# A change to a kernel

A Trainium2 kernel in raw Bass. Each change is traced through the code before it is run; then its result is given, and at the end why.

## The inputs

From the reference program:

~~~python
kernel_name = 'mk_gps_d1_gnn_r16_cf8a9a'
~~~

The reference program's inputs, by name, type and shape:

~~~text
x: float32 [6250, 256]
src: int32 [100000]
dst: int32 [100000]
L0_gnn_W1: float32 [256, 256]
L0_gnn_b1: float32 [256]
L0_gnn_W2: float32 [256, 256]
L0_gnn_b2: float32 [256]
L0_mix_Wq: float32 [256, 256]
L0_mix_Wkv: float32 [512, 256]
L0_mix_Wproj: float32 [256, 256]
L0_mix_bproj: float32 [256]
L0_ffn_Wr: float32 [256, 8]
L0_ffn_br: float32 [8]
L0_ffn_ln_g: float32 [8, 256]
L0_ffn_ln_b: float32 [8, 256]
L0_ffn_W1: float32 [8, 256, 1024]
L0_ffn_b1: float32 [8, 1024]
L0_ffn_W2: float32 [8, 1024, 256]
L0_ffn_b2: float32 [8, 256]
~~~

## The kernel

This version passes the check below. Parts that the changes do not touch are left out, as marked.

~~~python
import concourse.bass as bass
from concourse import mybir
from contextlib import ExitStack
F32 = mybir.dt.float32
F32R = mybir.dt.float32r
I32 = mybir.dt.int32
U16 = mybir.dt.uint16
BF16 = mybir.dt.bfloat16
ALU = mybir.AluOpType
ACT = mybir.ActivationFunctionType
AX = mybir.AxisListType
DVE_ENGINE, PE_ENGINE, SP_ENGINE = mybir.EngineType.DVE, mybir.EngineType.PE, mybir.EngineType.SP
P = 128
N, D, E = 6250, 256, 100000
NT = -(-N // P)
TAIL = N - (NT - 1) * P
ET = -(-E // P)
EPAD = ET * P - E
PAD_DST = 1 << 14
SPI = 17
STEPS = NT * SPI
assert STEPS >= ET + NT - 1
DX = D + 4
CODE = 1 << 13
assert CODE + NT * P < 0x7F80
BLOCKS = NT + STEPS - (ET + NT - 1)
PAIRS = -(-NT // 2)
assert BLOCKS >= 2 * PAIRS + 2
SG = -(-STEPS // P)
ROWS, SELS, FOUR = 32, 12, 4
LOADED = 4
TURN = 16
BEHIND, FREED_AT = 16, 8
assert ROWS > BEHIND and ROWS & (ROWS - 1) == 0 and PAD_DST + NT < 1 << 16 and BLOCKS * D < 1 << 16 and ET < 1 << 16
HEADS, HD = 8, 32
NX, HID = 8, 1024
KC = D // P
HC = HID // P
TS = 256
FT = (2 * N + NX * (TS - 1)) // TS
SC = FT * TS // P
DUMP = FT * TS
FAR = 1 << 13
assert N <= FAR
WIDE = KC * HID + HC * D
O_W2 = KC * HID
SPLIT = 2 * -(-NX * WIDE // (2 * NT))
SMALL = HC + 2 * KC + D
O_B1 = 0
O_G = O_B1 + HC
O_B = O_G + KC
O_B2 = O_B + KC
SP_P, SP_W = 125, 800
assert SP_P * SP_W == E
XCH = 7
XIN = NT // XCH
assert NT % XCH == 0
WEIGHTS_AT = 9
LN_EPS = 1e-5
DEN_MIN = 1e-6
AHEAD = 6
PSB = 4
assert AHEAD >= PSB + 2 and SELS == 3 * FOUR and STEPS <= SG * P - FOUR
def gps_layer(nc, x, src, dst, wqkv, wproj, bproj, gw1, gb1, gw2, gb2, wr, br, wide, vectors, out):
    whole = ExitStack()
    sems = {}
    def sem(name):
        if name not in sems:
            sems[name] = nc.alloc_semaphore(name=name)
        return sems[name]
    def retire(*kept):
        done = [n for n in sems if n not in kept]
        nc.clear_and_free_semaphores([sems.pop(n) for n in done])
        for n in done:
            tallies.pop(n, None)
        nc.all_engine_barrier()
    def dram(name, shape, dt):
        return nc.dram_tensor(name, shape, dt, kind="Internal").ap()
    def sb(ctx, name, shape, dt=F32):
        return ctx.enter_context(nc.sbuf_tensor(name, shape, dt))
    def banks(ctx, n):
        return [ctx.enter_context(nc.psum_tensor(f"{ctx_name[0]}_bank{i}", [P, 512], F32)) for i in range(n)]
    ctx_name = ["p"]
    tallies = {}
    def link(eng, s, ins):
        tallies[s] = tallies.get(s, 0) + 1
        ins.then_inc(sem(s), 1)
        eng.wait_ge(sem(s), tallies[s])
    e_dst = dram("edges_dst", [ET * P, 1], I32)
    e_src = dram("edges_src", [ET * P, 1], I32)
    tab_d = dram("step_words", [3, SG * P, 2], U16)
    table = [dram(f"rows_layer{i}", [n * P, D], F32) for i, n in enumerate((NT, 2 * PAIRS))]
    rows_x = dram("rows_x", [1 + NT * P, DX], F32)
    w_hi = dram("w_hi", [P, NT * SPLIT], F32)
    w_lo = dram("w_lo", [P, NT * SPLIT], F32)
    e_dst_rows = e_dst.rearrange("(t p) o -> t (p o)", p=P)
    e_src_rows = e_src.rearrange("(t p) o -> t (p o)", p=P)
    def by_turn(eng, body):
        body(0, 0, True)
        body(1, 1, True)
        with eng.Fori(1, NT // 2) as n:
            body(n * 2, 0, False)
            body(n * 2 + 1, 1, False)
        body(NT - 1, 0, False)
    with whole, nc.allow_non_contiguous_dma("a few columns of one word"):
        node = sb(whole, "node", [P, BLOCKS, D])
        ident = sb(whole, "ident", [P, P])
        ones = sb(whole, "ones", [P, P])
        dis = sb(whole, "dis", [P, BLOCKS])
        valid = sb(whole, "valid", [P, NT])
        w_qkv = sb(whole, "w_qkv", [P, KC, 3 * D])
        w_proj = sb(whole, "w_proj", [P, KC, D])
        w_g = [sb(whole, f"w_g{i}", [P, KC, D]) for i in range(2)]
        b_g = [sb(whole, f"b_g{i}", [P, D]) for i in range(2)]
        b_proj = sb(whole, "b_proj", [P, D])
        w_r = sb(whole, "w_r", [P, KC, NX])
        b_r = sb(whole, "b_r", [P, NX])
        slot_row = sb(whole, "slot_row", [P, SC], I32)
        slot_sum = sb(whole, "slot_sum", [P, SC], I32)
        slot_pick = sb(whole, "slot_pick", [P, SC, 2])
        which_i = sb(whole, "which_i", [1, FT], I32)
        acc_ctx = ExitStack()
        acc = sb(acc_ctx, "acc", [P, BLOCKS * D])
        accv = acc[:, :].rearrange("p (t d) -> p t d", d=D)
        xnv = acc[:, 0:NT * DX].rearrange("p (t d) -> p t d", d=DX)
        steps_ctx = ExitStack()
        iota_n = sb(steps_ctx, "iota_n", [P, P])
        dloc = sb(steps_ctx, "dloc", [P, SG * P])
        srcs = sb(steps_ctx, "srcs", [P, ET], I32)
        words = sb(steps_ctx, "words", [3, SG * P, 2], U16)
        ctx_q = sb(steps_ctx, "ctx_q", [P, KC, D])
        ks_h = sb(steps_ctx, "ks_h", [P, KC, HEADS])
        hmask = sb(steps_ctx, "hmask", [P, KC, HEADS])
        zero = sb(steps_ctx, "zero", [P, D])
        rstd0 = sb(steps_ctx, "rstd0", [P, NT])
        nmr0 = sb(steps_ctx, "nmr0", [P, NT])
        GP = (STEPS - 1) // 4
        assert GP * 4 >= ET + NT - 1
        pre_ctx = ExitStack()
        first = sb(pre_ctx, "first", [P, SG], I32)
        tile_no = sb(pre_ctx, "tile_no", [P, SG])
        s_no = sb(pre_ctx, "s_no", [P, SG])
        iota_s = sb(pre_ctx, "iota_s", [P, SG * P])
        s_no2 = sb(pre_ctx, "s_no2", [P, 2, 4])
        iota_k = sb(pre_ctx, "iota_k", [P, NT])
        ident_b = sb(pre_ctx, "ident_b", [P, P], BF16)
        ones_b = sb(pre_ctx, "ones_b", [P, 1], BF16)
        def first_of_tiles(eng, edges, name):
            mid = edges[P * P:P * P * (SG - 1)].rearrange("(g p w) -> p g w", p=P, w=P)
            end = (ET - 1) * P
            eng.dma_start(first[1:P, 0:1], edges[P:P * P].rearrange("(p w) -> p w", w=P)[:, 0:1]).then_inc(sem(name), 16)
            eng.dma_start(first[:, 1:SG - 1, None], mid[:, :, 0:1]).then_inc(sem(name), 16)
            eng.dma_start(first[0:ET - 1 - (SG - 1) * P, SG - 1:SG],
                          edges[(SG - 1) * P * P:end].rearrange("(p w) -> p w", w=P)[:, 0:1]).then_inc(sem(name), 16)
            eng.dma_start(first[ET - 1 - (SG - 1) * P:ET - (SG - 1) * P, SG - 1:SG],
                          edges[end:end + 1].rearrange("(p w) -> p w", w=1)).then_inc(sem(name), 16)
        with ExitStack() as ph:
            ctx_name[0] = "order"
            d_pm = sb(ph, "d_pm", [SP_P, SP_W + 1], I32)
            s_pm = sb(ph, "s_pm", [SP_P, SP_W], I32)
            b_i = sb(ph, "b_i", [SP_P, SP_W + 1], I32)
            b_f = sb(ph, "b_f", [SP_P, SP_W + 1])
            mask = sb(ph, "mask", [SP_P, SP_W])
            scan = sb(ph, "scan", [SP_P, SP_W])
            onesr = sb(ph, "onesr", [SP_P, SP_W])
            rank = sb(ph, "rank", [SP_P, SP_W])
            rank_i = sb(ph, "rank_i", [SP_P, SP_W], I32)
            tri = sb(ph, "tri", [P, P])
            bcur = sb(ph, "bcur", [SP_P, 1])
            base = sb(ph, "base", [SP_P, 1])
            shift = sb(ph, "shift", [SP_P, 1])
            viol = sb(ph, "viol", [SP_P, 1])
            flag = sb(ph, "flag", [1, 1], I32)
            padd = sb(ph, "padd", [1, EPAD], I32)
            pads = sb(ph, "pads", [1, EPAD], I32)
            ps = banks(ph, 2)
            with nc.Block() as block:
                @block.sync
                def _(sp):
                    sp.dma_start(d_pm[:, 0:SP_W], dst.rearrange("(p w) -> p w", w=SP_W)).then_inc(sem("dpm"), 16)
                    sp.wait_ge(sem("edge_mem"), 4)
                    with nc.allow_non_contiguous_dma("one word per row of edges"):
                        sp.dma_start(d_pm[0:SP_P - 1, SP_W:SP_W + 1],
# ... lines 184 to 250 left out
                def _(v):
# ... lines 252 to 263 left out
                    v.wait_ge(sem("viol_sum"), 1)
                    v.tensor_scalar(flag[:, :], ps[0][0:1, 0:1], 1.0, None, ALU.min).then_inc(sem("flag"), 1)
                    v.wait_ge(sem("flag"), 1)
                    unordered = v.value_load(flag[0:1, 0:1], min_val=0, max_val=1)
                    with v.If(unordered > 0):
                        link(v, "ord2", v.tensor_scalar(b_f[:, :], b_i[:, :], float(NT - 1), None, ALU.min))
                        link(v, "ord2", v.memset(bcur[:, :], 0.0))
                        link(v, "ord2", v.memset(base[:, :], -1.0))
# ... lines 272 to 292 left out
                def _(t):
                    t.wait_ge(sem("consts"), 15)
                    t.wait_ge(sem("viol"), 1)
                    t.matmul(ps[0][0:1, 0:1], viol[:, :], ones[0:SP_P, 0:1], start=True, stop=True).then_inc(sem("viol_sum"), 1)
                    t.wait_ge(sem("flag"), 1)
                    unordered = t.value_load(flag[0:1, 0:1], min_val=0, max_val=1)
                    with t.If(unordered > 0):
                        with t.Fori(0, NT) as b:
                            t.wait_ge(sem("ord_tot"), b + 1)
                            t.matmul(ps[0][0:SP_P, 0:1], tri[0:SP_P, 0:SP_P], viol[:, :], start=True, stop=True)
                            t.matmul(ps[1][0:SP_P, 0:1], ones[0:SP_P, 0:SP_P], viol[:, :], start=True, stop=True).then_inc(sem("ord_sum"), 1)
        LO, HI = 32, P // 32
        CNT_P = (P, GP - P)
        SCOL = HI * 4
        with ExitStack() as ph:
# ... lines 308 to 310 left out
            before = sb(ph, "before", [P, SG, SG * P], BF16)
# ... lines 312 to 317 left out
            rows_f = sb(ph, "rows_f", [P, SG, P])
            z_i = sb(ph, "z_i", [P, STEPS - 1], I32)
            hi_i = sb(ph, "hi_i0", [P, STEPS - 1], I32)
            lo_b = sb(ph, "lo_b", [P, STEPS - 1], BF16)
            hi_b = sb(ph, "hi_b", [P, STEPS - 1], BF16)
            hi_hot = sb(ph, "hi_hot", [P, HI, STEPS - 1], BF16)
            lo_flat = acc[:, :].bitcast(BF16)
            lo_hot = lo_flat.rearrange("p (l s) -> p l s", l=LO)
# ... lines 326 to 337 left out
            ps = ph.enter_context(nc.psum_tensor("prep_ps", [P, 8 * 512], F32))
# ... lines 339 to 341 left out
            ROW_COLS = ((0, 4 * P), (4 * P, SG * P))
            SCALE_V, SCALE_A = (0, 2, 4, 6), (1, 3, 5)
            def count_out(eng, c, lo, hi, op):
                eng.wait_ge(sem("counted"), c + 1)
                op(cnt_s[:, :, lo:hi], ps[:, lo * SCOL:hi * SCOL].rearrange("q (p c) -> q c p", c=SCOL)
                   ).then_inc(sem(f"cnt_{c}"), 1)
            with nc.Block() as block:
# ... lines 349 to 380 left out
                def _(pool):
                    pool.wait_ge(sem("copy_d"), 32)
                    for g in range(SG):
                        pool.wait_ge(sem("t_i"), g + 1)
                        at = bass.IndirectOffsetOnAxis(ap=t_i[:, g:g + 1], axis=0)
                        pool.indirect_dma_start(rows_i[:, 0, g, :], None, e_dst_rows, at).then_inc(sem("rows_d"), 16)
                    pool.wait_ge(sem("counted"), 2)
                    pool.memset(acc[:, NT * D:BLOCKS * D], 0.0).then_inc(sem("acc_tail"), 1)
                @block.vector
                def _(v):
                    v.wait_ge(sem("first"), 64)
                    v.wait_ge(sem("prep_c"), 4)
                    link(v, "prp", v.tensor_scalar(tb_i[:, :], first[:, :], 7, None, ALU.arith_shift_right))
                    link(v, "prp", v.scalar_tensor_tensor(tb[:, :], tb_i[:, :], float(NT - 1), tile_no[:, :], ALU.min, ALU.add))
                    def tiles_before(g):
                        lo = max(g - 1, 0) * P
                        v.tensor_scalar(before[:, g, lo:SG * P], iota_s[:, lo:SG * P], tb[:, g:g + 1], None,
                                        ALU.is_ge).then_inc(sem("before"), 1)
# ... lines 399 to 421 left out
                    def means(lo, hi):
                        for c in range(lo, hi):
                            v.wait_ge(sem(f"x_in{c}"), 16)
                            if c == XIN - 1:
                                v.wait_ge(sem("x_last"), 16)
                            for t in range(c * XCH, (c + 1) * XCH):
                                v.bn_stats(stat[:, t, :], node[:, t, :]).then_inc(sem("stat"), 1)
                    means(0, 2)
                    v.wait_ge(sem("rows_d"), SG * 16)
                    for g in range(SG):
                        v.tensor_scalar(rows_b[:, g, :], rows_i[:, 0, g, :], b_128[:, g:g + 1], float(P),
                                        ALU.subtract, ALU.min).then_inc(sem("rows_b"), 1)
                    for j, (lo, hi) in enumerate(((0, 4 * P), (4 * P, STEPS - 1))):
                        v.wait_ge(sem("rows_t"), j + 1)
                        v.tensor_copy(z_i[:, lo:hi], ps_dst[:, lo:hi]).then_inc(sem("z_i"), 1)
# ... lines 437 to 473 left out
                    v.wait_ge(sem("by"), 2)
                    for c in range(XIN):
                        for k in SCALE_V:
                            i = c * XCH + k
                            v.tensor_scalar(accv[:, i, :], node[:, i, :], by_x[:, i:i + 1], by_1[:, i:i + 1], ALU.mult, ALU.add
                                            ).then_inc(sem("scaled_v"), 1)
                @block.tensor
                def _(t):
                    for s in range(SG):
                        t.wait_ge(sem("before"), s + 1)
                        for g in range(s + 1):
                            ins = t.matmul(ps_tiles[:, s:s + 1], before[:, g, s * P:(s + 1) * P], ones_b[:, :],
                                           start=(g == 0), stop=(g == s))
                        ins.then_inc(sem("tiles"), 1)
                    for c, n in enumerate(CNT_P):
                        for q in range(4):
                            s = q * GP + c * P
                            last = min((s + n - 1) // P, SG - 1)
                            for g in range(last + 1):
                                ins = t.matmul(ps_tiles2[0:n, 4 * c + q:4 * c + q + 1], before[:, g, s:s + n], ones_b[:, :],
                                               start=(g == 0), stop=(g == last))
                    ins.then_inc(sem("tiles2"), 1)
                    t.wait_ge(sem("b_s"), 1)
                    for g in range(SG):
                        t.wait_ge(sem("rows_b"), g + 1)
                        ins = t.matmul(ps_dst[:, g * P:(g + 1) * P], rows_b[:, g, :], ident_b[:, :], start=True, stop=True)
                        if g % 4 == 3 or g == SG - 1:
                            ins.then_inc(sem("rows_t"), 1)
                    t.wait_ge(sem("rows_f"), 2)
                    for g in range(SG):
                        n = min(P, ET - g * P)
                        ins = t.transpose(ps_src[:, g * P:g * P + n], rows_f[0:n, g, :], ident[0:n, 0:n])
                        if g % 4 == 3 or g == SG - 1:
                            ins.then_inc(sem("rows_t"), 1)
                    t.wait_ge(sem("dloc"), 2)
                    t.wait_ge(sem("srcs"), 2)
                    t.wait_ge(sem("hots"), LO + HI)
                    for p in range(GP):
                        ins = t.matmul(ps[:, p * SCOL:(p + 1) * SCOL], lo_flat[:, p:LO * (STEPS - 1):GP],
                                       hi_flat[:, p:HI * (STEPS - 1):GP], start=True, stop=True)
                        if p == P - 1 or p == GP - 1:
                            ins.then_inc(sem("counted"), 1)
                    t.wait_ge(sem("b_s2"), 2)
                    for c, n in enumerate(CNT_P):
                        t.wait_ge(sem(f"cnt_{c}"), 2)
                        for g in range(4):
                            for h in range(HI):
                                ins = t.matmul(ps_tp[c][0:n, g * P + h * LO:g * P + (h + 1) * LO],
                                               cnt_s[:, h * 4 + g, c * P:c * P + n], ident_b[:, g:P:4], start=True, stop=True)
                        ins.then_inc(sem("cnt_tp"), 1)
                    t.wait_ge(sem("bind"), 2)
                    for c, n in enumerate(CNT_P):
                        t.wait_ge(sem("cnt_t"), c + 1)
                        for g in range(4):
                            ins = t.matmul(ps_deg, cnt_t[0:n, c, g, :], bind[0:n, c, g, :],
                                           start=(c == 0 and g == 0), stop=(c == 1 and g == 3))
                    ins.then_inc(sem("deg"), 1)
                @block.scalar
                def _(a):
                    for c in range(XIN):
                        n = XCH - (c == XIN - 1)
                        a.dma_start(node[:, c * XCH:c * XCH + n, :],
                                    x[c * XCH * P:(c * XCH + n) * P, :].rearrange("(t p) d -> p t d", p=P)
                                    ).then_inc(sem(f"x_in{c}"), 16)
                    a.wait_ge(sem("tail0"), 1)
                    a.dma_start(node[0:TAIL, NT - 1, :], x[(NT - 1) * P:N, :]).then_inc(sem("x_last"), 16)
                    for j, (lo, hi) in enumerate(ROW_COLS):
                        a.wait_ge(sem("z_i"), j + 1)
                        a.activation(dloc[:, lo:hi], ps_dst[:, lo:hi], ACT.Copy).then_inc(sem("dloc"), 1)
                    a.wait_ge(sem("hi_i"), 1)
                    a.activation(hi_b[:, :], hi_i[:, :], ACT.Copy).then_inc(sem("hi_b"), 1)
                    a.wait_ge(sem("rows_s"), 32)
                    n = ET % P
                    a.activation(rows_f[:, 0:SG - 1, :], rows_i[:, 1, 0:SG - 1, :], ACT.Copy).then_inc(sem("rows_f"), 1)
                    a.activation(rows_f[0:n, SG - 1, :], rows_i[0:n, 1, SG - 1, :], ACT.Copy).then_inc(sem("rows_f"), 1)
                    for j, (lo, hi) in enumerate(((0, 4 * P), (4 * P, ET))):
                        a.wait_ge(sem("rows_t"), j + 3)
                        a.activation(srcs[:, lo:hi], ps_src[:, lo:hi], ACT.Copy).then_inc(sem("srcs"), 1)
                    a.wait_ge(sem("var"), 1)
                    a.activation(rstd0[:, :], rstd0[:, :], ACT.Sqrt).then_inc(sem("std"), 1)
                    count_out(a, 0, 64, P, lambda to, of: a.activation(to, of, ACT.Copy))
                    count_out(a, 1, 160, GP, lambda to, of: a.activation(to, of, ACT.Copy))
                    a.wait_ge(sem("cnt_tp"), 2)
                    a.wait_ge(sem("cnt_t"), 1)
                    a.activation(cnt_t[0:GP - P, 1, :, :].rearrange("p g d -> p (g d)"), ps_tp[1][0:GP - P, :], ACT.Copy
                                 ).then_inc(sem("cnt_t"), 1)
                    a.wait_ge(sem("deg"), 1)
                    a.activation(deg[:, :], ps_deg, ACT.Sqrt, bias=ones[:, 0:1]).then_inc(sem("std"), 1)
                    a.wait_ge(sem("by"), 2)
                    for c in range(XIN):
                        for k in SCALE_A:
                            i = c * XCH + k
                            a.activation(accv[:, i, :], node[:, i, :], ACT.Identity, scale=by_x[:, i:i + 1], bias=by_1[:, i:i + 1]
                                         ).then_inc(sem("scaled_a"), 1)
        pre_ctx.close()
        retire("zeroed")
        def gathers(pool, layer, rows):
            for n in range(ET):
                if n >= ROWS:
                    pool.wait_ge(sem(f"freed{layer}"), n - ROWS + 1)
                pool.indirect_dma_start(rows[:, (n + 1) % ROWS, :], None, table[layer],
                                        bass.IndirectOffsetOnAxis(ap=srcs[:, n:n + 1], axis=0)
                                        ).then_inc(sem(f"slot_{n % ROWS}"), 16)
        def steps_until_free(n):
            _, regs = nc.values_load_multi_w_load_instructions(
                words[2:3, n + 1:min(n + FREED_AT, ET - ROWS) + 1, 0], engines=(SP_ENGINE,), min_val=1, max_val=STEPS,
                skip_runtime_bounds_check_because="the first step of the next tile of edges")
            return list(regs)
        def tiles_here(sp, layer):
            until = []
            for n in range(ET):
                sp.wait_ge(sem(f"slot_{n % ROWS}"), (n // ROWS + 1 + layer * -(-(ET - n % ROWS) // ROWS)) * 16)
                sp.sem_inc(sem(f"here{layer}"), 1)
                m = n - BEHIND
                if 0 <= m < ET - ROWS:
                    if m % FREED_AT == 0:
                        until = steps_until_free(m)
                    sp.wait_ge(sem(f"summed{layer}"), until[m % FREED_AT])
                    sp.sem_inc(sem(f"freed{layer}"), 1)
        def step_bank(s):
            return step_ps[s % PSB][:, 0:D]
        def four_selects(v, layer, s):
            v.tensor_tensor(sel[:, s % SELS:s % SELS + FOUR, :], iota_n[:, None, :].to_broadcast([P, FOUR, P]),
                            dloc[:, s:s + FOUR, None].to_broadcast([P, FOUR, P]), ALU.is_equal
                            ).then_inc(sem(f"selected{layer}"), 1)
        def blocks_of(s):
            _, regs = nc.values_load_multi_w_load_instructions(
                words[1:2, s:min(s + LOADED, STEPS), 0], engines=(DVE_ENGINE,), min_val=0, max_val=(BLOCKS - 1) * D,
                skip_runtime_bounds_check_because="a step's tile is one of the step's number or less, by less than the blocks")
            return list(regs)
        def tiles_of(s):
            _, regs = nc.values_load_multi_w_load_instructions(
                words[0:1, s:min(s + LOADED, STEPS), 0], engines=(PE_ENGINE,), min_val=1, max_val=ET,
                skip_runtime_bounds_check_because="a count of tiles, 1 to ET")
            return list(regs)
        def step_add(v, layer, s, block):
            if s > 0:
                v.wait_ge(sem(f"added{layer}"), s)
            to = acc[:, bass.ds(block, D)]
            v.tensor_tensor(to, to, step_bank(s), ALU.add).wait_op(sem(f"summed{layer}"), s + 1, "sem-ge"
                                                                   ).then_inc(sem(f"added{layer}"), 1)
        def step_sum(t, layer, s, here):
            slot = t.snap(here & (ROWS - 1))
            t.to_reg(slot)
            if s < PSB:
                t.wait_ge(sem(f"selected{layer}"), s // FOUR + 1)
            else:
                t.wait_ge(sem(f"added{layer}"), s - PSB + 1)
            t.matmul(step_bank(s), sel[:, s % SELS, :], rows_flat[:, bass.ds(slot * D, D)], start=True, stop=True
                     ).wait_op(sem(f"here{layer}"), t.to_reg(here), "sem-ge").then_inc(sem(f"summed{layer}"), 1)
        def vector_steps(v, layer, between):
            blocks = blocks_of(0)
            for s in range(0, 2 * FOUR, FOUR):
                four_selects(v, layer, s)
            for s in range(STEPS):
                if s % LOADED == 1 and s + LOADED - 1 < STEPS:
                    blocks.extend(blocks_of(s + LOADED - 1))
                if s % FOUR == 2 and s + AHEAD < STEPS:
                    four_selects(v, layer, s + AHEAD)
                step_add(v, layer, s, blocks[s])
                if s < NT * TURN:
                    between(s // TURN, s % TURN)
        def tensor_steps(t, layer, between):
            tiles = tiles_of(0)
            for s in range(STEPS):
                step_sum(t, layer, s, tiles[s])
                if s % LOADED == 1 and s + LOADED - 1 < STEPS:
                    tiles.extend(tiles_of(s + LOADED - 1))
                if s < NT * TURN:
                    between(s // TURN, s % TURN)
        def dense(ap):
            return ap.rearrange("p o d -> p (o d)")
        def tile(buf, t):
            return dense(buf[:, bass.ds(t, 1), :])
        with ExitStack() as ph:
            ctx_name[0] = "l0"
            rows = sb(ph, "rows0", [P, ROWS, D])
            rows_flat = rows[:, :, :].rearrange("p r d -> p (r d)")
            sel = sb(ph, "sel0", [P, SELS, P])
            xc = sb(ph, "xc0", [P, D])
            xt = sb(ph, "xt0", [P, KC, P])
            eq = sb(ph, "eq", [P, 2 * D])
            qk = sb(ph, "qk", [P, D])
            vv = sb(ph, "vv", [P, D])
            bk = banks(ph, 8)
            step_ps, ps_t, ps_q, ps_v, ps_c, ps_k = bk[0:PSB], bk[PSB], bk[PSB + 1], bk[PSB + 2], bk[PSB + 3], bk[PSB + 3][:, D:]
            with nc.Block() as block:
                @block.sync
                def _(sp):
                    tiles_here(sp, 0)
                @block.gpsimd
                def _(pool):
                    gathers(pool, 0, rows)
                @block.scalar
                def _(a):
                    def one(i, is_first):
                        if not is_first:
                            a.wait_ge(sem("m_xt_ps"), i)
                        a.activation(xc[:, :], tile(node, i), ACT.Identity, scale=rstd0[:, bass.ds(i, 1)],
                                     bias=nmr0[:, bass.ds(i, 1)]).then_inc(sem("m_xc"), 1)
                        a.wait_ge(sem("m_xt_ps"), i + 1)
                        a.activation(xt[:, :, :].rearrange("p c n -> p (c n)"), ps_t[:, 0:KC * P], ACT.Copy
                                     ).then_inc(sem("m_xt"), 1)
                        a.wait_ge(sem("m_qkv"), i + 1)
                        if not is_first:
                            a.wait_ge(sem("m_k"), i)
                        a.activation(eq[:, :], ps_q[:, :], ACT.Exp).then_inc(sem("m_exp"), 1)
                        if not is_first:
                            a.wait_ge(sem("m_kv"), i)
                        a.activation(vv[:, :], ps_v[:, 0:D], ACT.Copy).then_inc(sem("m_v"), 1)
                    for i in range(NT):
                        one(i, i == 0)
                @block.vector
                def _(v):
                    def between(i, k):
                        is_first = i == 0
                        if k == 8:
                            v.wait_ge(sem("m_exp"), i + 1)
                            v.tensor_scalar(eq[:, :], eq[:, :], 1.0, None, ALU.min).then_inc(sem("m_min"), 1)
                            v.wait_ge(sem("m_min"), i + 1)
                            v.wait_ge(sem("m_xt_ps"), i + 1)
                            v.scalar_tensor_tensor(tile(node, i), ps_q[:, 0:D], 0.0, eq[:, 0:D],
                                                   ALU.max, ALU.add).then_inc(sem("m_q"), 1)
                            if not is_first:
                                v.wait_ge(sem("m_kv"), i)
                            v.scalar_tensor_tensor(qk[:, :], ps_q[:, D:2 * D], 0.0, eq[:, D:2 * D],
                                                   ALU.max, ALU.add).then_inc(sem("m_k"), 1)
                    vector_steps(v, 0, between)
                    v.wait_ge(sem("m_closed"), 1)
                    for c in range(KC):
                        v.tensor_tensor(ctx_q[:, c, 0:P].rearrange("p (h d) -> p h d", d=HD),
                                        ps_c[:, c * P:(c + 1) * P].rearrange("p (h d) -> p h d", d=HD),
                                        hmask[:, c, 4 * c:4 * c + 4, None].to_broadcast([P, 4, HD]), ALU.mult
                                        ).then_inc(sem("ctx"), 1)
                        v.tensor_scalar(ks_h[:, c, :], hmask[:, c, :], ps_k[:, c:c + 1], None, ALU.mult
                                        ).then_inc(sem("ctx"), 1)
                @block.tensor
                def _(t):
                    t.wait_ge(sem("zeroed"), 1)
                    t.matmul(ps_c[:, 0:D], zero[:, 0:P], zero[:, 0:D], start=True, stop=False, skip_group_check=True)
                    t.matmul(ps_k[:, 0:KC], zero[:, 0:P], zero[:, 0:KC], start=True, stop=False, skip_group_check=True)
                    def between(i, k):
                        is_first = i == 0
                        if k == 0:
                            if not is_first:
                                t.wait_ge(sem("m_xt"), i)
                            t.wait_ge(sem("m_xc"), i + 1)
                            for c in range(KC):
                                ins = t.transpose(ps_t[:, c * P:(c + 1) * P], xc[:, c * P:(c + 1) * P], ident[:, :])
                            ins.then_inc(sem("m_xt_ps"), 1)
                        if k == 3:
                            t.wait_ge(sem("m_xt"), i + 1)
                            if not is_first:
                                t.wait_ge(sem("m_k"), i)
                                t.wait_ge(sem("m_v"), i)
                            for lo, n, to in ((0, 2 * D, ps_q), (2 * D, D, ps_v)):
                                for c in range(KC):
                                    ins = t.matmul(to[:, 0:n], xt[:, c, :], w_qkv[:, c, lo:lo + n],
                                                   start=(c == 0), stop=(c == KC - 1))
                            ins.then_inc(sem("m_qkv"), 1)
                        if k == 13:
                            t.wait_ge(sem("m_k"), i + 1)
                            t.wait_ge(sem("m_v"), i + 1)
                            for c in range(KC):
                                t.matmul(ps_c[:, c * P:(c + 1) * P], vv[:, c * P:(c + 1) * P], qk[:, c * P:(c + 1) * P],
                                         start=False, stop=False, skip_group_check=True)
                                ins = t.matmul(ps_k[:, c:c + 1], qk[:, c * P:(c + 1) * P], valid[:, bass.ds(i, 1)],
                                               start=False, stop=False, skip_group_check=True)
                            ins.then_inc(sem("m_kv"), 1)
                    tensor_steps(t, 0, between)
                    t.matmul(ps_c[:, 0:D], zero[:, 0:P], zero[:, 0:D], start=False, stop=True, skip_group_check=True)
                    t.matmul(ps_k[:, 0:KC], zero[:, 0:P], zero[:, 0:KC], start=False, stop=True, skip_group_check=True
                             ).then_inc(sem("m_closed"), 1)
        LAG = 2
        def slots(eng, body, lag=LAG):
            for n in range(PAIRS + lag):
                body(n, n % 2, lambda d: 0 <= n - d < PAIRS)
        def later(eng, name, count, n, d):
            if not isinstance(n, int) or n - d >= 0:
                eng.wait_ge(sem(name), count)
        def pair(buf, n):
            return buf[:, bass.ds(n * 2, 2), :]
        def flat2(ap):
            return ap.rearrange("p h d -> p (h d)")
        def conv_scalar(a, layer, more=None, lag=LAG):
            def scale(n, q):
                later(a, f"c_t{layer}", n - 1, n, 2)
                for h in range(2):
                    a.activation(sc[q][:, h, :], tile(accv, n * 2 + h), ACT.Copy, scale=dis[:, bass.ds(n * 2 + h, 1)]
                                 ).then_inc(sem(f"c_sc{layer}"), 1)
# ... lines 764 to 778 left out
        def conv_tensor(t, layer, more=None, lag=LAG):
# ... lines 780 to 798 left out
        def conv_vector(v, layer, n, q, has):
# ... lines 800 to 806 left out
            if has(2):
                v.wait_ge(sem(f"c_e{layer}"), n - 1)
                v.tensor_scalar(ez[q][:, :], ez[q][:, :], 1.0, -1.0, ALU.min, ALU.add).then_inc(sem(f"c_k{layer}"), 1)
                v.wait_ge(sem(f"c_k{layer}"), n - 1)
                later(v, f"c_u{layer}", n - 3, n, 4)
                v.scalar_tensor_tensor(hh[q][:, :], zz[q][:, :], 0.0, ez[q][:, :], ALU.max, ALU.add
                                       ).then_inc(sem(f"c_h{layer}"), 1)
        def conv_views(whole_buf):
            part = [whole_buf[:, i, :] for i in range(10)]
            return ([p.rearrange("p (h d) -> p h d", h=2) for p in part[0:2]], part[2:4], part[4:6], part[6:8], part[8:10])
        with ExitStack() as ph:
            ctx_name[0] = "c0"
# ... lines 819 to 824 left out
                def _(sp):
                    def body(n, q, has):
                        if has(2):
                            sp.wait_ge(sem("c_u0"), n - 1)
                            sp.dma_start(table[1][bass.ds((n - 2) * 2 * P, 2 * P), :].rearrange("(h p) d -> p h d", p=P),
                                         pair(accv, n - 2)).then_inc(sem("tab1"), 16)
                    slots(sp, body)
                    sp.wait_ge(sem("tab1"), PAIRS * 16)
                @block.gpsimd
                def _(pool):
                    def body(n, q, has):
                        if has(2):
                            pool.wait_ge(sem("c_h0"), n - 1)
                            pool.tensor_tensor(pair(accv, n - 2), hh[q][:, :].rearrange("p (h d) -> p h d", h=2),
                                               dis[:, bass.ds((n - 2) * 2, 2), None].to_broadcast([P, 2, D]), ALU.mult
                                               ).then_inc(sem("c_u0"), 1)
                    slots(pool, body)
                @block.tensor
                def _(t):
                    t.wait_ge(sem("ctx"), 2 * KC)
                    for c in range(KC):
                        ins = t.matmul(ps_m[:, c * D:(c + 1) * D], ctx_q[:, c, 0:P], w_proj[:, c, :], start=True, stop=True)
                    ins.then_inc(sem("ctx_w"), 1)
                    conv_tensor(t, 0)
                @block.scalar
                def _(a):
                    a.wait_ge(sem("ctx_w"), 1)
                    a.activation(ctx_q[:, :, :].rearrange("p c o -> p (c o)"), ps_m[:, :], ACT.Copy).then_inc(sem("ctx_s"), 1)
                    conv_scalar(a, 0)
                @block.vector
                def _(v):
                    slots(v, lambda n, q, has: conv_vector(v, 0, n, q, has))
        with ExitStack() as ph:
            ctx_name[0] = "l1"
            rows = sb(ph, "rows1", [P, ROWS, D])
            rows_flat = rows[:, :, :].rearrange("p r d -> p (r d)")
            sel = sb(ph, "sel1", [P, SELS, P])
            qc = sb(ph, "qc", [P, D])
            qt = sb(ph, "qt", [P, KC, P])
# ... lines 864 to 869 left out
            wlo = sb(ph, "wlo", [P, SPLIT], F32R)
            bk = banks(ph, PSB + 4)
            step_ps, ps_t, ps_d, ps_t2, ps_o = bk[0:PSB], bk[PSB], bk[PSB + 1], bk[PSB + 2], bk[PSB + 3]
            with nc.Block() as block:
                @block.sync
                def _(sp):
                    tiles_here(sp, 1)
                @block.gpsimd
                def _(pool):
                    gathers(pool, 1, rows)
                @block.scalar
                def _(a):
                    def loads(i, is_first):
                        if not is_first:
                            a.wait_ge(sem("a_xadd"), i)
                        if i < NT - 1:
                            a.dma_start(xb[:, :], x[i * P:(i + 1) * P, :]).then_inc(sem("a_x"), 16)
                        else:
                            a.wait_ge(sem("a_xzero"), 1)
                            a.dma_start(xb[0:TAIL, :], x[i * P:N, :]).then_inc(sem("a_x"), 16)
                        if not is_first:
                            a.wait_ge(sem("w_lo"), i)
                        a.dma_start(wraw[:, :], wide[:, i * SPLIT:(i + 1) * SPLIT]).then_inc(sem("w_raw"), 16)
                    def one(i, is_first):
# ... lines 894 to 896 left out
                        if not is_first:
                            a.wait_ge(sem("w_lo"), i)
                            for to, of in ((w_hi, whi), (w_lo, wlo)):
                                a.dma_start(to[:, (i - 1) * SPLIT:i * SPLIT], of[:, :].bitcast(F32)).then_inc(sem("w_st"), 16)
                        loads(i, is_first)
                        a.wait_ge(sem("a_t"), i + 1)
# ... lines 903 to 917 left out
                    a.wait_ge(sem("w_lo"), NT)
                    for to, of in ((w_hi, whi), (w_lo, wlo)):
                        a.dma_start(to[:, (NT - 1) * SPLIT:NT * SPLIT], of[:, :].bitcast(F32)).then_inc(sem("w_st"), 16)
                    a.wait_ge(sem("w_st"), NT * 32)
                @block.vector
                def _(v):
                    def between(i, k):
                        is_first = i == 0
                        if k == 0 and i == NT - 1:
                            v.wait_ge(sem("a_xadd"), NT - 1)
                            v.memset(xb[:, :], 0.0).then_inc(sem("a_xzero"), 1)
# ... lines 929 to 988 left out
        with ExitStack() as ph:
# ... lines 990 to 1009 left out
            both = sb(ph, "both", [P, NT])
# ... lines 1011 to 1029 left out
            one8 = sb(ph, "one8", [P, NX])
            ge = sb(ph, "ge", [1, FT, NX])
            which = sb(ph, "which", [1, FT])
            bk = banks(ph, 7)
            ps_t, ps_z, ps_l, ps_a, ps_b = bk[0:2], bk[2:4], bk[4], bk[5], bk[6]
            ps_xt = (ps_a, ps_b)
            with nc.Block() as block:
# ... lines 1037 to 1079 left out
                    def body(n, q, has):
                        if has(2):
                            pool.wait_ge(sem("c_h1"), n - 1)
                            pool.tensor_tensor(pair(node, n - 2), pair(node, n - 2),
                                               hh[q][:, :].rearrange("p (h d) -> p h d", h=2), ALU.add
                                               ).then_inc(sem("c_u1"), 1)
# ... lines 1086 to 1088 left out
                    def copies(n, q, has):
                        if has(3):
                            a.wait_ge(sem("f_t"), n - 2)
                            later(a, "f_l", n - 4, n, 5)
                            a.activation(xst[1 - q][:, :], ps_xt[1 - q][:, :], ACT.Copy).then_inc(sem("f_at"), 1)
# ... lines 1094 to 1108 left out
                def _(t):
# ... lines 1110 to 1135 left out
                    for c in range(XIN):
                        for k in range(XCH):
                            t.wait_ge(sem("f_hot"), c * XCH + k + 1)
                            for j in range(2):
                                ins = t.matmul(ps_z[j][:, 0:SC], lo_hot[c % 2][:, k, j, :], hi_id[c % 2][:, k, j, :],
                                               start=(c == 0 and k == 0), stop=(c == XIN - 1 and k == XCH - 1),
                                               skip_group_check=True)
                        ins.then_inc(sem("f_inv"), 1)
                @block.vector
                def _(v):
                    def b8(ap):
                        return ap[:, :, None].to_broadcast([P, NT, NX])
                    def b49(ap):
                        return ap[:, None, :].to_broadcast([P, NT, NX])
                    def body(n, q, has):
                        conv_vector(v, 1, n, q, has)
                        if has(3):
                            v.wait_ge(sem("c_u1"), n - 2)
                            for h in range(2):
                                v.bn_stats(stat[:, (n - 3) * 2 + h, :], node[:, (n - 3) * 2 + h, :]).then_inc(sem("f_s"), 1)
# ... lines 1156 to 1216 left out
                    link(v, "f_v", v.tensor_tensor(st[:, :], st[:, :], n_f[:, :], ALU.subtract))
                    link(v, "f_v", v.tensor_tensor(ge[:, :, :], st[0:1, None, :].to_broadcast([1, FT, NX]),
                                                   starts[:, :, None].to_broadcast([1, FT, NX]), ALU.is_le))
                    link(v, "f_v", v.tensor_reduce(which[:, :], ge[:, :, :], AX.X, ALU.add))
                    v.tensor_scalar(which_i[:, :], which[:, :], 1.0, float(-1), ALU.mult, ALU.add).then_inc(sem("f_which"), 1)
                    link(v, "f_v", v.tensor_tensor(incl[:, :, :], incl[:, :, :], tot[:, :, :], ALU.subtract))
# ... lines 1223 to 1256 left out
        with ExitStack() as ph:
# ... lines 1258 to 1275 left out
            def pairs(eng, body, peeled=1):
                body(0, 0, True, False)
                body(1, 1, True, False)
                with eng.Fori(1, FT // 2 - peeled) as n:
                    body(n * 2, 0, False, False)
                    body(n * 2 + 1, 1, False, False)
                for n in range(FT - 2 * peeled, FT):
                    body(n, n % 2, False, n == FT - 1)
            def three(t, to, a, b, first, last):
                t.matmul(to, a[0], b[0], start=first, stop=False)
                t.matmul(to, a[0], b[1], start=False, stop=False)
                return t.matmul(to, a[1], b[0], start=False, stop=last)
            with nc.Block() as block:
                @block.sync
                def _(sp):
                    def first_half(q, e):
                        for to, of in ((wh[q], w_hi), (wl[q], w_lo)):
                            sp.dma_start(to[:, 0:O_W2].bitcast(F32), of[:, bass.ds(e * WIDE, O_W2)]
                                         ).then_inc(sem(f"load_{q}"), 16)
                        sp.dma_start(vec[q][:, 0:O_B2], vectors[:, bass.ds(e * SMALL, O_B2)]).then_inc(sem(f"load_{q}"), 16)
                    def second_half(q, e):
                        for to, of in ((wh[q], w_hi), (wl[q], w_lo)):
                            sp.dma_start(to[:, O_W2:WIDE].bitcast(F32), of[:, bass.ds(e * WIDE + O_W2, WIDE - O_W2)]
                                         ).then_inc(sem(f"load_{2 + q}"), 16)
                        sp.dma_start(vec[q][:, O_B2:SMALL], vectors[:, bass.ds(e * SMALL + O_B2, D)]
                                     ).then_inc(sem(f"load_{2 + q}"), 16)
                    def one(n, q, is_first, is_last):
                        e = sp.value_load(which_i[0:1, bass.ds(n, 1)], min_val=0, max_val=NX - 1)
                        if is_first:
                            first_half(q, e)
                            second_half(q, e)
                        else:
                            was = sp.value_load(which_i[0:1, bass.ds(n - 2, 1)], min_val=0, max_val=NX - 1)
                            sp.wait_ge(sem("e_g"), n * HC - HC)
# ... lines 1310 to 1322 left out
                def _(a):
                    def scaled(n, q, is_first):
                        a.wait_ge(sem(f"load_{q}"), (n - q) * 24 + 48)
                        a.wait_ge(sem("e_t"), n + 1)
                        if not (is_first and q == 0):
                            a.wait_ge(sem("e_xs"), n * 2)
                        for c in range(KC):
                            a.activation(xe[:, c, :], ps_x[:, c * TS:(c + 1) * TS], ACT.Identity,
                                         scale=vec[q][:, O_G + c:O_G + c + 1], bias=vec[q][:, O_B + c:O_B + c + 1]
                                         ).then_inc(sem("e_xe"), 1)
                    def one(n, q, is_first, is_last):
                        for m in range(HC):
                            a.wait_ge(sem("e_h"), n * HC + m + 1)
                            if not (is_first and q == 0 and m < 4):
                                a.wait_ge(sem("e_hs"), (n * HC + m - 3) * 2)
                            a.activation(hr[:, m % 4, :], ps_h[m % 4][:, 0:TS], ACT.Gelu,
                                         bias=vec[q][:, O_B1 + m:O_B1 + m + 1]).then_inc(sem("e_g"), 1)
                        if not is_last:
                            scaled(n + 1, 1 - q, is_first and q == 0)
                    scaled(0, 0, True)
                    pairs(a, one)
                @block.vector
                def _(v):
                    def split_x(n, q, is_first):
                        v.wait_ge(sem("e_xe"), n * KC + KC)
                        if not (is_first and q == 0):
                            v.wait_ge(sem("e_h"), n * HC)
                        v.tensor_copy(xh[:, :, :], xe[:, :, :]).then_inc(sem("e_xs"), 1)
                        v.wait_ge(sem("e_xs"), n * 2 + 1)
                        v.tensor_tensor(xl[:, :, :], xe[:, :, :], xh[:, :, :].bitcast(F32), ALU.subtract).then_inc(sem("e_xs"), 1)
# ... lines 1353 to 1379 left out
                def _(pool):
                    def gather(n, q, is_first):
                        if not is_first:
                            pool.wait_ge(sem("e_t"), n - 1)
                        pool.tensor_copy(g_row[q][:, :], slot_row[:, bass.ds(n * 2, 2)]).then_inc(sem("e_row"), 1)
                        pool.wait_ge(sem("e_row"), n + 1)
                        pool.nop(nofuse=True)
                        for h in range(2):
                            pool.indirect_dma_start(xr[q][:, h, :], None, rows_x,
                                                    bass.IndirectOffsetOnAxis(ap=g_row[q][:, h:h + 1], axis=0)
                                                    ).then_inc(sem(f"rows_{q}"), 16)
                    def weigh(n, q):
                        pool.wait_ge(sem(f"rows_{q}"), (n - q) * 16 + 32)
                        pool.tensor_tensor(w_two[:, :, :], xr[q][:, :, D:D + 2], slot_pick[:, bass.ds(n * 2, 2), :], ALU.mult
                                           ).then_inc(sem("e_w2"), 1)
                        pool.wait_ge(sem("e_w2"), n + 1)
                        pool.tensor_tensor(w_slot[q][:, :], w_two[:, :, 0], w_two[:, :, 1], ALU.add).then_inc(sem("e_w"), 1)
                        pool.wait_ge(sem("e_w"), n + 1)
                    def one(n, q, is_first, is_last):
                        if not (isinstance(n, int) and n + 1 >= FT):
                            weigh(n + 1, 1 - q)
                        if not (isinstance(n, int) and n + 3 >= FT):
                            gather(n + 3, 1 - q, False)
                        if not (is_first and q == 0):
                            for h in range(2):
                                pool.wait_ge(sem(f"e_add{h}"), n * 16)
# ... lines 1406 to 1421 left out
                def _(t):
                    def transposes(n, q, is_first):
                        t.wait_ge(sem(f"rows_{q}"), (n - q) * 16 + 32)
                        if not is_first:
                            t.wait_ge(sem("e_xe"), n * KC)
                        for h in range(2):
                            for c in range(KC):
                                ins = t.transpose(ps_x[:, c * TS + h * P:c * TS + (h + 1) * P],
                                                  xr[q][:, h, c * P:(c + 1) * P], ident[:, :])
                        ins.then_inc(sem("e_t"), 1)
                    def one(n, q, is_first, is_last):
                        t.wait_ge(sem("e_xs"), n * 2 + 2)
                        t.wait_ge(sem(f"load_{q}"), (n - q) * 24 + 48)
                        for m in range(HC):
                            if not (is_first and q == 0 and m < 4):
                                t.wait_ge(sem("e_g"), n * HC + m - 3)
                            for c in range(KC):
# ... lines 1439 to 1444 left out
                        t.wait_ge(sem(f"load_{2 + q}"), (n - q) * 24 + 48)
                        if not (is_first and q == 0):
                            t.wait_ge(sem("e_yb"), n)
                        for h in range(2):
# ... lines 1449 to 1458 left out
def _layout(inputs):
# ... lines 1460 to 1470 left out
    ], axis=2).reshape(P, NX * SMALL)
    return {
        "x": f["x"], "src": f["src"], "dst": f["dst"],
        "wqkv": np.concatenate([f["L0_mix_Wq"].T, f["L0_mix_Wkv"].T], axis=1),
# ... lines 1475 to 1479 left out
def kernel(**inputs):
    import numpy as np
    import concourse.bacc as bacc
    from concourse.bass_utils import run_bass_kernel_spmd
    arrays = _layout(inputs)
    nc = bacc.Bacc("TRN2", target_bir_lowering=False, num_devices=1)
    args = [nc.dram_tensor(name, a.shape, mybir.dt.from_np(a.dtype), kind="ExternalInput").ap()
            for name, a in arrays.items()]
    out = nc.dram_tensor("out", (N, D), F32, kind="ExternalOutput").ap()
    gps_layer(nc, *args, out)
    r = run_bass_kernel_spmd(nc, [arrays], core_ids=[0])
    return r.results[0]["out"]
~~~

## The check

Each version is built for the chip and then run in the instruction-level simulator with its race detector on. The run must end, and the outputs must be finite and agree with the reference within bounds. A version can fail by a data race, a semaphore race, a deadlock, NaN or inf, wrong values, a read of memory that it has not written, or a refusal by the build. The simulator fills memory that was never written with NaN and refuses most reads of bytes that still belong to an earlier tile.

## Change 1, to the kernel above

~~~diff
--- before.py
+++ after.py
@@ -27,7 +27,7 @@
 PAIRS = -(-NT // 2)
 assert BLOCKS >= 2 * PAIRS + 2
 SG = -(-STEPS // P)
-ROWS, SELS, FOUR = 32, 12, 4
+ROWS, SELS, FOUR = 32, 16, 4
 LOADED = 4
 TURN = 16
 BEHIND, FREED_AT = 16, 8
@@ -58,9 +58,10 @@
 WEIGHTS_AT = 9
 LN_EPS = 1e-5
 DEN_MIN = 1e-6
-AHEAD = 6
 PSB = 4
-assert AHEAD >= PSB + 2 and SELS == 3 * FOUR and STEPS <= SG * P - FOUR
+HALVES = 2 * PSB
+AHEAD = HALVES + 2
+assert AHEAD % FOUR == 2 and SELS >= AHEAD + FOUR and SELS % FOUR == 0 and STEPS <= SG * P - FOUR
 def gps_layer(nc, x, src, dst, wqkv, wproj, bproj, gw1, gb1, gw2, gb2, wr, br, wide, vectors, out):
     whole = ExitStack()
     sems = {}
@@ -591,7 +592,7 @@
                     sp.wait_ge(sem(f"summed{layer}"), until[m % FREED_AT])
                     sp.sem_inc(sem(f"freed{layer}"), 1)
         def step_bank(s):
-            return step_ps[s % PSB][:, 0:D]
+            return step_ps[s % PSB][:, s // PSB % 2 * D:(s // PSB % 2 + 1) * D]
         def four_selects(v, layer, s):
             v.tensor_tensor(sel[:, s % SELS:s % SELS + FOUR, :], iota_n[:, None, :].to_broadcast([P, FOUR, P]),
                             dloc[:, s:s + FOUR, None].to_broadcast([P, FOUR, P]), ALU.is_equal
@@ -615,15 +616,15 @@
         def step_sum(t, layer, s, here):
             slot = t.snap(here & (ROWS - 1))
             t.to_reg(slot)
-            if s < PSB:
+            if s < HALVES:
                 t.wait_ge(sem(f"selected{layer}"), s // FOUR + 1)
             else:
-                t.wait_ge(sem(f"added{layer}"), s - PSB + 1)
+                t.wait_ge(sem(f"added{layer}"), s - HALVES + 1)
             t.matmul(step_bank(s), sel[:, s % SELS, :], rows_flat[:, bass.ds(slot * D, D)], start=True, stop=True
                      ).wait_op(sem(f"here{layer}"), t.to_reg(here), "sem-ge").then_inc(sem(f"summed{layer}"), 1)
         def vector_steps(v, layer, between):
             blocks = blocks_of(0)
-            for s in range(0, 2 * FOUR, FOUR):
+            for s in range(0, AHEAD + 2, FOUR):
                 four_selects(v, layer, s)
             for s in range(STEPS):
                 if s % LOADED == 1 and s + LOADED - 1 < STEPS:
~~~

### Trace

1. The diff, hunk by hunk.
   - `SELS` goes from 12 to 16, so `sel0` and `sel1` hold 16 selector slots of `P` columns each.
   - `AHEAD` goes from 6 to 10 through `HALVES = 2 * PSB` = 8. The assert is reworded.
   - `step_bank(s)` now picks columns 0:256 or 256:512 of bank `s % 4`, by `s // 4 % 2`.
   - `step_sum` uses `HALVES` in place of `PSB`: `selected{layer}` for s < 8, and `added{layer}` >= s - 7 after that.
   - `vector_steps` preselects over `range(0, 12, 4)`, which is three groups instead of two.

2. Constants. N = 6250 gives NT = 49. ET = 782, STEPS = 833 and SG = 7. In the assert, 10 % 4 = 2, 16 >= 14, 16 % 4 = 0 and 833 <= 892, so it holds. `sel` grows by 4 * 128 * 4 = 2048 bytes per partition. For layer 0 the printed buffers are `node` and `acc` at 53248 each, `rows0` at 32768, `sel0` at 8192, and about 40 KB of the rest. That is under 190 KB, clear of the roughly 208 KiB usable. Some of layer 1's buffers are left out, so its total cannot be formed exactly; the growth is small.

3. Can a selector slot be overwritten before its matmul reads it? The preselect fills groups 0, 4 and 8 into slots 0..11. At s = 2 the loop calls `four_selects(v, layer, 12)`, which fills the fresh slots 12..15. At s = 6 it selects 16..19 into slots 0..3, which held steps 0..3. Before it on the vector queue stands the add of step 5, whose `wait_op(sem(f"summed{layer}"), s + 1, ...)` needs `summed` >= 6, so matmuls 0..5 are done. In the middle, at s = 402, the target is group 412 in slots 12..15, which held steps 396..399, and add 401 has waited for `summed` >= 402. The slots are free.

4. Is a group selected before its matmul reads it? For s = 0..7 the wait is `selected` >= 1 or 2. For s = 8 the wait is `added` >= 1. Group 8 was issued before any add, and VectorE is a strict FIFO. For s = 12, group 12 is issued at loop trip 2, before add 2, and matmul 12 waits for `added` >= 5. In general group s is issued at trip s - 10, while matmul s waits on add s - 8. Add s - 8 itself waits for `added` >= s - 8, a later completion than that of the select. The old distances were 6 and 4, with the same margin of two adds. The last call is at s = 822 for columns 832..835 of `dloc`, inside 896. The preselect and the loop together leave no gap.

5. Can the deeper window block? Matmul s needs add s - 8, and add s needs matmul s and add s - 1, so no cycle arises among the steps. The `between` hooks stay at the same k values, and the tensor queue is held by a weaker condition than before. `rows` slots are still freed on `summed`, which matmuls alone raise. No new circular wait appears.

6. Do the two halves overlap in bytes, and does `start=True` harm the neighbour half? Step 0 writes bank 0 columns 0:256, step 4 bank 0 columns 256:512, and step 8 columns 0:256 again. Step 8 waits for `added` >= 1, so step 0's sum has been read. Each matmul is a whole group with `start=True, stop=True`. Per the Trainium skill's PSUM page, starting a group clears the written bits of the whole 2 KiB bank but leaves the data. Nothing is accumulated later in the neighbour half, so its values survive. No wrong sum follows from the bits.

7. Can TensorE write a bank while VectorE reads it? Before the change, matmul s waited for `added` >= s - 3, which is add s - 4, the previous user of the same bank. That kept the engines apart by bank. Now take s = 8: it writes bank 0 columns 0:256 after `added` >= 1. The add of step 4 reads `step_bank(4)`, bank 0 columns 256:512. It waits for `summed` >= 5 and `added` >= 4, neither of which concerns matmul 8. Matmul 8 needs only `added` >= 1, which says nothing about add 4. Neither access waits for the other, so the pair is unordered.

8. The earlier pair, s = 4 against add 0. Matmul 4 now waits only for `selected` >= 2, which both preselect groups satisfy. It writes bank 0 columns 256:512. Add 0 reads bank 0 columns 0:256 after `summed` >= 1. Once matmul 0 is done, add 0 may start while matmul 4 runs three matmuls later, and no semaphore stands between them. Does the operand use the same quadrants? Both cover all 128 partitions, so all four quadrants coincide.

9. Do disjoint columns excuse it? The Trainium skill's PSUM page says that a TensorE write and a VectorE read of one bank and quadrant at the same time raise `PSUM_COLLISION`, disjoint columns included, and tells kernels to guard by bank and not by address. The surrounding code keeps to this: `count_out` splits at 64, `P` and 160, which times 16 columns are bank boundaries, and the scalar copy into `dloc` waits for `z_i` before reading the bank that VectorE read. The new halves break that separation. The suspicion stands for each s >= 4 against add s - 4.

10. Does an incidental order close it? The `between` hooks make TensorE wait on `m_k` or `m_xt` only at certain k of each 16 steps. For s = 4 in layer 0, the k = 3 hook waits for `m_xt` >= 1, a ScalarE copy, which says nothing of add 0. At k = 13 the wait `m_k` >= i + 1 orders adds through that turn's k = 8, so matmul 14 is ordered after add 8, yet add 10 against matmul 14 stays open. The pair in layer 1 has the same form; its `between` is partly left out.

11. Weighing. Selectors, counts, bits and progress all close. What remains is the missing order between a matmul into one half of a bank and VectorE's read of the other half, first met at matmul 4 against add 0 and then through hundreds of steps. Column values would be correct in a model that compares bytes only, which is the one way this could pass. The check names PSUM bank conflicts among its races, so the forecast is a data race on a step bank in layer 0.

Verdict before the run: it fails with a data race (chance of passing: 9 in 100).

### Result

The version failed with a data race.

~~~text
PsumBankConflict: PSUM bank conflict (core 0): PE WRITE(l0_bank0) and the earlier DVE READ(l0_bank0) both use PSUM bank 0, partitions 0-31, and nothing orders them: the earlier instruction is DVE instruction #181 and engine PE is only synchronized with DVE instructions through #179.
Prior Instruction I-9218 : DVE TensorTensor wait:S[summed0]>=1 out=[dt.float32@acc_set:R[DVE_tmp_9221][[13312, 128], [1, 256]]] in=[dt.float32@acc_set:R[DVE_tmp_9221][[13312, 128], [1, 256]], dt.float32@l0_bank0_set:[[512, 128], [1, 256]]] op=AluOpType.add  update:S[added0]++1
Current Instruction I-16714 :  PE Matmult wait:S[here0]>=R[PE_tmp_load_words_16671] out=[dt.float32@l0_bank0_set+256:[[512, 128], [1, 256]]] in=[dt.float32@rows0_set:R[PE_tmp_16712][[8192, 128], [1, 256]], dt.float32@sel0_set+512:[[2048, 128], [1, 128]]] start_tensor_calc=True stop_tensor_calc=True tile_size=(128, 128) tile_position=(0, 0)  update:S[summed0]++1
~~~

## Trying a fix

Step 8 found this: I-16714 is matmul 4, writing `l0_bank0_set+256`; I-9218, DVE #181, is add 0, while PE knows DVE only through #179. Pairing adjacent steps per bank permits order by bank with a deeper window; the shared helpers also mend layer 1.

~~~diff
--- before.py
+++ after.py
@@ -593,5 +593,5 @@
                     sp.sem_inc(sem(f"freed{layer}"), 1)
         def step_bank(s):
-            return step_ps[s % PSB][:, s // PSB % 2 * D:(s // PSB % 2 + 1) * D]
+            return step_ps[s // 2 % PSB][:, s % 2 * D:(s % 2 + 1) * D]
         def four_selects(v, layer, s):
             v.tensor_tensor(sel[:, s % SELS:s % SELS + FOUR, :], iota_n[:, None, :].to_broadcast([P, FOUR, P]),
@@ -612,5 +612,5 @@
                 v.wait_ge(sem(f"added{layer}"), s)
             to = acc[:, bass.ds(block, D)]
-            v.tensor_tensor(to, to, step_bank(s), ALU.add).wait_op(sem(f"summed{layer}"), s + 1, "sem-ge"
+            v.tensor_tensor(to, to, step_bank(s), ALU.add).wait_op(sem(f"summed{layer}"), min(s | 1, STEPS - 1) + 1, "sem-ge"
                                                                    ).then_inc(sem(f"added{layer}"), 1)
         def step_sum(t, layer, s, here):
@@ -620,5 +620,5 @@
                 t.wait_ge(sem(f"selected{layer}"), s // FOUR + 1)
             else:
-                t.wait_ge(sem(f"added{layer}"), s - HALVES + 1)
+                t.wait_ge(sem(f"added{layer}"), s - HALVES + 2 - s % 2)
             t.matmul(step_bank(s), sel[:, s % SELS, :], rows_flat[:, bass.ds(slot * D, D)], start=True, stop=True
                      ).wait_op(sem(f"here{layer}"), t.to_reg(here), "sem-ge").then_inc(sem(f"summed{layer}"), 1)
~~~

Both matmuls of a pair finish before its first add, and both adds finish before the bank is rewritten: matmul 8 waits for two adds. The last step, 832, has no partner, so `min` caps its wait at 833. Selector margins hold. The new risk is a deadlock if a left-out layer 1 hook on TensorE at an even k waits for VectorE's hook at that same k; the printed layer 0 hooks show no such pair. Chance of passing: 87 in 100.

The patched version passed the check.

The run confirms that the new pairing and its two waits leave no unordered use of a step bank. The left-out layer 1 hooks caused no deadlock; that risk was a guess. The patch cures the fault. It gives up the overlap of an even add with the next step's matmul, and an even matmul from 8 on waits for one add more. No hunk was tested alone, and the patched version was not run on a chip.

## Why change 1 failed

Separation goes by bank and quadrant, not by columns. The Trainium skill's PSUM page states that TensorE writing and VectorE reading the same bank and quadrant at once raise an error and can return wrong data. Before the change, `s - PSB + 1` made each reuse of a bank wait for that bank's last add. A chip would be exposed too; not run.

The trace in hindsight. The forecast was right, by the real cause. Steps 7 and 8 decided it. Step 8 has two slips. "which both preselect groups satisfy" is false: `range(0, AHEAD + 2, FOUR)` issues three groups, as step 1 says, and the first two satisfy the wait. "three matmuls later" is false: step 4's matmul is the fourth step matmul after step 0's. Step 11 also has a slip: "The check names PSUM bank conflicts among its races" is not so, since the check as printed names a data race and a semaphore race but no bank conflict. The result settles step 11's doubt about a model comparing bytes only: the checker counts banks. Step 10's layer 1 remark rests partly on a left-out `between`. The failing run named only a layer 0 pair; the patched version passed with both layers on the shared helpers, and no second fault showed.

To carry over. When a change packs two results into one PSUM bank, check that every access to one half is ordered against every access by another engine to the other half in the same quadrant, reads and writes alike, because disjoint columns do not separate two engines within a bank and quadrant.
